# A change to a kernel

A Trainium2 kernel in raw Bass. Each change is traced through the code before it is run; then its result is given, and at the end why.

## The inputs

From the reference program:

~~~python
kernel_name = 'mk_cond_resid_d4_seqx_r8_6dbbe5'
~~~

The reference program's inputs, by name, type and shape:

~~~text
x: float32 [32, 32, 256]
cond_2048: float32 [32, 256]
L0_cond_coupling: float32 [256, 256]
L0_cond_bias: float32 [256]
L1_cond_W_ih: float32 [256, 768]
L1_cond_W_hh: float32 [256, 768]
L1_cond_b_ih: float32 [768]
L1_cond_b_hh: float32 [768]
L3_cond_rms_weight: float32 [256]
L3_cond_Wk: float32 [256, 256]
L3_cond_Wo: float32 [256, 256]
L3_cond_ln_gamma: float32 [256]
L3_cond_ln_beta: float32 [256]
~~~

## The kernel

This version passes the check below. Parts that the changes do not touch are left out, as marked.

~~~python
from contextlib import ExitStack
import numpy as np
import concourse.bass as bass
from concourse import mybir
F32 = mybir.dt.float32
BF16 = mybir.dt.bfloat16
F16 = mybir.dt.float16
I32 = mybir.dt.int32
ALU = mybir.AluOpType
ACT = mybir.ActivationFunctionType
AX_X = mybir.AxisListType.X
P = 128
B, T, N = 32, 32, 256
R = N // P
J = 4
W = R * B
TILES = B // 4
FIRST = 3
MIDDLE = 10
PEEL = 3
NBLK = 8
EPS = 1e-6
DT, EPSN, ALPHA, BETA, CLAMP = 0.01, 0.08, 0.7, 0.8, 20.0
C = 0.5 * DT
SHIFT = ALPHA / BETA
def stage_coefficients():
    e = np.eye(5)
    p, q1, q2, q3, q4 = e
    a = EPSN * C
    p2 = p + a * (q1 - BETA * p)
    p3 = p + a * (q2 - BETA * p2)
    p4 = p + 2 * a * (q3 - BETA * p3)
    pn = p + a / 3 * ((q1 - BETA * p) + 2 * (q2 - BETA * p2) + 2 * (q3 - BETA * p3) + (q4 - BETA * p4))
    l3 = q1 - C * p2
    l4 = q1 - 2 * C * p3
    lf = (-q1 + q2 + 2 * q3 + q4) / 3 - C / 3 * p4
    return l3, l4, lf, pn
L3C, L4C, LFC, PNC = (tuple(float(v) for v in x) for x in stage_coefficients())
PU = PNC[4]
RATE = {1: C, 2: C, 3: 2 * C, 4: C / 3}
LINEAR = {1: (-C, 0.0), 2: L3C, 3: L4C, 4: LFC}
ONTO = [(1, 0), (2, 0), (2, 1), (3, 0), (3, 1), (3, 2), (4, 0), (4, 1), (4, 2), (4, 3)]
def share(s, k):
    return LINEAR[s][k] / RATE[s] * (PU if k == 0 else 1.0)
K_ID, K_FEAT, K_IND, K_BD, K_HALF, K_END = 0, 128, 130, 162, 178, 182
# ... lines 46 to 60 left out
def build(nc, x, cond, cond_t, coup_t, l0_bias, w_ih, w_hh, gate_b, rms_w, wk_t, wo_t, gamma, beta, konst, kbsel, out):
    with ExitStack() as ctx:
        def sb(name, shape, dt=F32):
            return ctx.enter_context(nc.sbuf_tensor(name, shape, dt))
        def ps(name, shape, dt=F32):
            return ctx.enter_context(nc.psum_tensor(name, shape, dt))
        def sem(name):
            return ctx.enter_context(nc.semaphore(name))
        kon = sb("kon", [P, K_END])
        bselw = sb("bselw", [P, P])
        bselb = sb("bselb", [P, P], BF16)
        coup = sb("coup", [P, R, N])
        condT = sb("condT", [P, W])
# ... lines 74 to 89 left out
        bsrc = sb("bsrc", [8, N])
        bres = sb("bres", [8, N])
        bprt = sb("bprt", [8, N], BF16)
        bmov = sb("bmov", [P, N], BF16)
        x1 = sb("x1", [P, 2, W])
        hT = sb("hT", [P, W])
# ... lines 96 to 141 left out
        p_l0 = ps("p_l0", [P, 512])
        p_gru = [ps(f"p_gru{i}", [P, 512]) for i in range(2)]
        p_x = ps("p_x", [P, 512])
        p_x3 = ps("p_x3", [P, 4, 2, N])
        scratch = nc.dram_tensor("grid_scratch", [B, N], F32, kind="Internal").ap()
        ident = kon[:, K_ID:K_ID + P]
        ld_coup, ld_cond, ld_kon = sem("ld_coup"), sem("ld_cond"), sem("ld_kon")
        ld_grid, ld_ih, ld_hh, ld_bias, ld_att, ld_kb = sem("ld_grid"), sem("ld_ih"), sem("ld_hh"), sem("ld_bias"), sem("ld_att"), sem("ld_kb")
        ld_first, ld_x = sem("ld_first"), sem("ld_x")
        ld_ix = [sem(f"ld_ix{h}") for h in range(8)]
        zeroed, grid_step, grid_ready, grid_out = sem("zeroed"), sem("grid_step"), sem("grid_ready"), sem("grid_out")
        dbias_ready, drv_ready = sem("dbias_ready"), sem("drv_ready")
        part_ready, rest_ready, bias_ready, bias_act, qk_ready = sem("part_ready"), sem("rest_ready"), sem("bias_ready"), sem("bias_act"), sem("qk_ready")
        q_ready, q_kept, clipped, t_ready = sem("q_ready"), sem("q_kept"), sem("clipped"), sem("t_ready")
        sq_ready, g3_ready, base_ready, coupled = sem("sq_ready"), sem("g3_ready"), sem("base_ready"), sem("coupled")
        acc_done, p_ready, p_next, p_shown, onto_ready = sem("acc_done"), sem("p_ready"), sem("p_next"), sem("p_shown"), sem("onto_ready")
        z1_ready, z2_ready, z34_ready = sem("z1_ready"), sem("z2_ready"), sem("z34_ready")
        x1_ready, x2_ready, x2_last, zh_ready = sem("x1_ready"), sem("x2_ready"), sem("x2_last"), sem("zh_ready")
        gate_psum, rz_ready, zg_ready, zc_ready, n_ready = sem("gate_psum"), sem("rz_ready"), sem("zg_ready"), sem("zc_ready"), sem("n_ready")
        rn_ready, pre_ready, un_ready, hB_ready, hT_ready = (
            sem("rn_ready"), sem("pre_ready"), sem("un_ready"), sem("hB_ready"), sem("hT_ready"))
        first_act = sem("first_act")
        h0_ready, un_last, hB_last = sem("h0_ready"), sem("un_last"), sem("hB_last")
        dist_ready, hat_ready, mix_pool, mix_dve = sem("dist_ready"), sem("hat_ready"), sem("mix_pool"), sem("mix_dve")
        x3_psum, x3_act, x3_dve, x3b_ready = sem("x3_psum"), sem("x3_act"), sem("x3_dve"), sem("x3b_ready")
        blk_psum, blk_ready, blkT_psum, blkT_ready = sem("blk_psum"), sem("blk_ready"), sem("blkT_psum"), sem("blkT_ready")
        key_psum, val_psum, val_ready, ss_ready, sc_ready, ms_ready, rs_ready, score_ready = (
            sem("key_psum"), sem("val_psum"), sem("val_ready"), sem("ss_ready"), sem("sc_ready"), sem("ms_ready"),
            sem("rs_ready"), sem("score_ready"))
        soft_step, exp_ready, attw_ready, y_psum = sem("soft_step"), sem("exp_ready"), sem("attw_ready"), sem("y_psum")
        stat_done, mv_ready, var_ready, rstd_ready, nbias_ready, nrm_act, nrm_dve, gam_pool, y_pool, y_dve, stored = (
            sem("stat_done"), sem("mv_ready"), sem("var_ready"), sem("rstd_ready"), sem("nbias_ready"), sem("nrm_act"), sem("nrm_dve"),
            sem("gam_pool"), sem("y_pool"), sem("y_dve"), sem("stored"))
        q_of = {1: q1, 2: q2, 3: q3, 4: q4}
        bank = {s: p_x3[:, s % 2, 0, 0:W] for s in range(1, 5)}
# ... lines 177 to 182 left out
        SELF = {2: -C, 3: -2 * C, 4: -(C / 3 + LFC[4])}
        SOFT = 7
        def add_identity(engine, queue, b):
            queue.wait_ge(hat_ready, (b + 1) * R)
            diag = hat[:, b * R * N:(b + 1) * R * N].rearrange("p (r q n) -> p (r q) n", r=R, n=P)[:, 0:R * R:R + 1, :]
            return engine.tensor_tensor(diag, diag, ident.rearrange("p (o n) -> p o n", o=1).broadcast_to([P, R, P]), ALU.add)
        block = ctx.enter_context(nc.Block())
        @block.sync
        def _(sp):
            sp.dma_start(coup[:, :, :], coup_t).then_inc(ld_coup, 16)
            sp.dma_start(lb[:, :], l0_bias).then_inc(ld_cond, 16)
            sp.dma_start(xT[:, 0:FIRST, :], x[:, 0:FIRST, :]).then_inc(ld_first, 16)
            sp.dma_start(bsrc[:, :], gate_b).then_inc(ld_bias, 16)
            sp.dma_start(bselw[:, :], kbsel).then_inc(ld_kb, 16)
            sp.dma_start(wih[:, :, :, :], w_ih).then_inc(ld_ih, 16)
            sp.dma_start(whh[:, :, :, :], w_hh).then_inc(ld_hh, 16)
            sp.dma_start(xT[:, FIRST:T, :], x[:, FIRST:T, :]).then_inc(ld_x, 16)
            sp.wait_ge(grid_ready, 1)
            sp.dma_start(scratch.rearrange("b (q f) -> (b q) f", f=64), gridx[:, :]).then_inc(grid_out, 16)
            sp.wait_ge(grid_out, 16)
            flat = scratch.rearrange("b n -> (b n)")
            for h in range(8):
                seg = B * N // 8
                if h:
                    sp.wait_ge(q_kept, 4 * (4 * h - 2))
                sp.dma_start(ixb[:, seg * h:seg * (h + 1)],
                             flat[seg * h:seg * (h + 1)].partition_broadcast(P)).then_inc(ld_ix[h], 16)
            sp.dma_start(wkT[:, :, :], wk_t).then_inc(ld_att, 16)
            sp.dma_start(woT[:, :, :], wo_t).then_inc(ld_att, 16)
            sp.dma_start(rmsb[:, :], rms_w.partition_broadcast(P)).then_inc(ld_att, 16)
            sp.dma_start(gam[:, :], gamma.partition_broadcast(P)).then_inc(ld_att, 16)
            sp.dma_start(bet[:, :], beta.partition_broadcast(P)).then_inc(ld_att, 16)
            sp.dma_start(qvb[:, :], cond[1, :].partition_broadcast(P)).then_inc(ld_att, 16)
            for g in (0, 1, 4, 5):
                if g < 2:
                    sp.wait_ge(y_pool, g + 1)
                else:
                    sp.wait_ge(y_dve, g + 1)
                sp.dma_start(out[4 * g:4 * g + 4, :, :].rearrange("b t n -> (b t) n"), yout[:, g, :]).then_inc(stored, 16)
            sp.wait_ge(stored, 16 * TILES)
        @block.scalar
        def _(act):
            act.dma_start(condT[:, :], cond_t).then_inc(ld_cond, 16)
            act.dma_start(kon[:, :], konst).then_inc(ld_kon, 16)
            act.dma_start(gridn[:, :], cond.rearrange("b (q f) -> (b q) f", f=64)).then_inc(ld_grid, 16)
            def show_p(t):
                if t:
                    act.wait_ge(p_next, t)
                else:
                    act.wait_ge(p_ready, 1)
                nc.scalar.copy(pu_psum, pu[:, :]).then_inc(p_shown, 1)
            def first_drive(i):
                act.wait_ge(ld_first, 16)
                act.wait_ge(dbias_ready, 1)
                for r in range(R):
                    ins = nc.scalar.activation(drv[:, 0:FIRST, i, 32 * r:32 * r + 32], xT[:, 0:FIRST, 32 * r:32 * r + 32], ACT.Identity,
                                               bias=dbias[:, i, r:r + 1], scale=1.0 / share(i + 1, 0))
                ins.then_inc(first_act, 1)
            def hat_dist(b, r):
                nc.scalar.activation(dist[:, r, :], ixb[:, bass.ds(b * N, N)], ACT.Abs,
                                     bias=kon[:, K_FEAT + r:K_FEAT + r + 1]).then_inc(dist_ready, 1)
            def hat_weight(b, r):
                act.wait_ge(dist_ready, b * R + (r + 1))
                nc.scalar.activation(hat[:, bass.ds(b * R * N + r * N, N)], dist[:, r, :], ACT.Relu,
                                     bias=1.0, scale=-1.0).then_inc(hat_ready, 1)
            def bias_part(n):
                if n == 0:
                    act.wait_ge(zeroed, 2)
                    act.wait_ge(ld_bias, 16)
                    nc.scalar.copy(bmov[0:8, :], bsrc[:, :]).then_inc(part_ready, 1)
                else:
                    act.wait_ge(rest_ready, 1)
                    nc.scalar.copy(bprt[:, :], bres[:, :]).then_inc(part_ready, 1)
                    nc.scalar.copy(bmov[32:40, :], bres[:, :]).then_inc(bias_act, 1)
            def gate_rz(u):
                act.wait_ge(gate_psum, u + 1)
                nc.scalar.activation(rz[:, :, :].rearrange("p g f -> p (g f)"), p_gru[u_parity[0]][:, 64:192],
                                     ACT.Tanh, scale=0.5).then_inc(rz_ready, 1)
                act.wait_ge(rz_ready, u + 1)
                nc.scalar.activation(zg[:, :], rz[:, 1, :], ACT.Copy, bias=0.5, scale=0.5).then_inc(zg_ready, 1)
                nc.scalar.activation(zc[:, :], rz[:, 1, :], ACT.Copy, bias=-0.5, scale=0.5).then_inc(zc_ready, 1)
            def gate_n(u):
                act.wait_ge(pre_ready, u + 1)
                nc.scalar.activation(ng[:, :], pre[:, :], ACT.Tanh).then_inc(n_ready, 1)
            u_parity = [0]
            def step(t, network, gates, hats):
                u_parity[0] = t % 2
                for s in range(1, 5):
                    if network:
                        if t or s > 1:
                            act.wait_ge(q_ready, t * 4 + s - 1)
                        else:
                            act.wait_ge(ld_cond, 32)
                        src = q_psum if t or s > 1 else condT[:, :]
                        nc.scalar.activation(t_full[:, :], src, ACT.Tanh).then_inc(t_ready, 1)
                        nc.scalar.activation(sq_psum, src, ACT.Square, scale=(RATE[s] / 3) ** 0.5).then_inc(sq_ready, 1)
                    if t == 0 and s == 1:
                        first_drive(2)
                        first_drive(3)
                    if s == 1:
                        if network:
                            show_p(t)
                        if gates:
                            gate_rz(t - 2)
                    if t == 0 and s == 1:
                        bias_part(0)
                    if t == 0 and s == 3:
                        bias_part(1)
                    if s == 4 and t == 0:
                        act.wait_ge(ld_kb, 16)
                        nc.scalar.copy(bselb[:, :], bselw[:, :]).then_inc(bias_act, 1)
                    if s == 2:
                        if gates:
                            gate_n(t - 2)
                        if hats:
                            if (t - PEEL) % 4 == 0:
                                act.wait_ge(ld_ix[(t - PEEL) // 4], 16)
                            hat_dist(t - PEEL, 0)
                    if s == 3:
                        if hats:
                            hat_weight(t - PEEL, 0)
                            hat_dist(t - PEEL, 1)
                    if s == 4:
                        if hats:
                            hat_weight(t - PEEL, 1)
            for t in range(PEEL):
                step(t, True, t >= 2, False)
            for t in range(PEEL, T):
                step(t, True, True, True)
            def hat_batch(b):
                act.wait_ge(hat_ready, b * R)
                hat_dist(b, 0)
                hat_dist(b, 1)
                hat_weight(b, 0)
                hat_weight(b, 1)
            step(T, False, True, False)
            hat_batch(T - 3)
            act.wait_ge(hat_ready, (T - 2) * R)
            hat_dist(T - 2, 0)
            step(T + 1, False, True, False)
            hat_dist(T - 2, 1)
            hat_weight(T - 2, 0)
            hat_weight(T - 2, 1)
            hat_batch(T - 1)
            def sampled(g):
                act.wait_ge(x3_psum, g + 1)
                nc.scalar.copy(x3[:, g, :], p_x3[:, g % 4, g // 4, :]).then_inc(x3_act, 1)
            def keys(h):
                act.wait_ge(blkT_psum, h + 1)
                nc.scalar.copy(blkT[:, h, :, :].rearrange("p c n -> p (c n)"), p_l0[:, h * N:h * N + N]).then_inc(blkT_ready, 1)
            def squares(h):
                act.wait_ge(key_psum, h + 1)
                nc.scalar.activation(junk[:, h, 0, :], p_gru[h][:, 0:N], ACT.Square, scale=N ** -0.5,
                                     accum_out=ss[:, h:h + 1]).then_inc(ss_ready, 1)
                act.wait_ge(val_psum, h + 1)
                nc.scalar.copy(val[:, h, :], p_gru[1 - h][:, N:2 * N]).then_inc(val_ready, 1)
            def exps(h):
                act.wait_ge(soft_step, SOFT * h + 3)
                nc.scalar.activation(soft[:, h, 2, :], soft[:, h, 1, :], ACT.Exp).then_inc(exp_ready, 1)
            def norms(m):
                act.wait_ge(nbias_ready, m // 2 + 1)
                for g in (2 * m, 2 * m + 1):
                    nc.scalar.activation(nrm[:, g, :], p_x3[:, g % 4, g // 4, :], ACT.Identity, bias=nbias[:, g:g + 1],
                                         scale=rstd[:, g:g + 1]).then_inc(nrm_act, 1)
            def block_sums(h):
                act.wait_ge(blk_psum, h + 1)
                nc.scalar.copy(blk[:, h, :], p_x[:, 0:N]).then_inc(blk_ready, 1)
            sampled(0)
            sampled(2)
# ... lines 352 to 363 left out
            for n, g in enumerate((2, 3, 6, 7)):
                act.wait_ge(y_dve, n + 1)
                act.dma_start(out[4 * g:4 * g + 4, :, :].rearrange("b t n -> (b t) n"), yout[:, g, :]).then_inc(stored, 16)
        @block.tensor
        def _(pe):
            def inject(s, k, source, first):
                for j in range(J):
                    nc.tensor.matmul(bank[s][32 * j:32 * j + 32, :], onto[:, ONTO.index((s, k)), 32 * j:32 * j + 32], source,
                                     start=first, stop=False, skip_group_check=True)
            def couple(s):
                for rm in range(R):
                    for rnn in range(R):
                        for j in range(J):
                            ins = nc.tensor.matmul(bank[s][32 * j:32 * j + 32, 32 * rnn:32 * rnn + 32],
                                                   coup[:, rm, P * rnn + 32 * j:P * rnn + 32 * j + 32], t_full[:, 32 * rm:32 * rm + 32],
                                                   start=False, stop=rm == R - 1, skip_group_check=True)
                ins.then_inc(coupled, 1)
            def gate_bias(par):
                nc.tensor.matmul(p_gru[par][:, 0:N], bselb[:, :], bmov[:, :], start=True, stop=False, skip_group_check=True)
            def gate_x(par, r):
                for j in range(J):
                    nc.tensor.matmul(p_gru[par][32 * j:32 * j + 32, 0:192], x1[:, par, 32 * r:32 * r + 32],
                                     wih[:, r, j, :], start=False, stop=False, skip_group_check=True)
            def gate_h(par, r):
                for j in range(J):
                    ins = nc.tensor.matmul(p_gru[par][32 * j:32 * j + 32, 64:256], hT[:, 32 * r:32 * r + 32],
                                           whh[:, r, j, :], start=False, stop=(r == R - 1),
                                           skip_group_check=True)
                if r == R - 1:
                    ins.then_inc(gate_psum, 1)
            def keep_warm(bank, count):
                for _ in range(count):
                    nc.tensor.matmul(bank, bselb[:, :], bmov[:, :], start=True, stop=True, skip_group_check=True)
            def step(t, later, products, par):
                pe.wait_ge(z1_ready, t + 1)
                if later:
                    pe.wait_ge(q_kept, t * 4 - 1)
                inject(1, 0, z[:, 0, :], True)
                pe.wait_ge(t_ready, t * 4 + 1)
                couple(1)
                pe.wait_ge(z2_ready, t + 1)
                pe.wait_ge(clipped, t + 1)
                if later:
                    pe.wait_ge(q_kept, t * 4)
                inject(2, 0, z[:, 1, :], True)
                inject(2, 1, q1[:, :], False)
                if products:
                    pe.wait_ge(x1_ready, t)
                    gate_x(par, 0)
                pe.wait_ge(t_ready, t * 4 + 2)
                couple(2)
                pe.wait_ge(z34_ready, t + 1)
                pe.wait_ge(q_kept, t * 4 + 1)
                inject(3, 0, z[:, 2, :], True)
                inject(3, 1, q1[:, :], False)
                inject(3, 2, q2[:, :], False)
                if products:
                    gate_x(par, 1)
                pe.wait_ge(t_ready, t * 4 + 3)
                couple(3)
                pe.wait_ge(q_kept, t * 4 + 2)
                inject(4, 0, z[:, 3, :], True)
                inject(4, 1, q1[:, :], False)
                inject(4, 2, q2[:, :], False)
                inject(4, 3, q3[:, :], False)
                if products:
                    pe.wait_ge(hT_ready, t)
                    gate_h(par, 0)
                pe.wait_ge(t_ready, t * 4 + 4)
                couple(4)
                if products:
                    gate_h(par, 1)
                    gate_bias(1 - par)
            def last_products(par):
                pe.wait_ge(x1_ready, T)
                gate_x(par, 0)
                gate_x(par, 1)
                pe.wait_ge(hT_ready, T)
                gate_h(par, 0)
                gate_h(par, 1)
            pe.wait_ge(ld_coup, 16)
            pe.wait_ge(onto_ready, 1)
            step(0, False, False, 1)
            pe.wait_ge(bias_ready, 1)
            pe.wait_ge(bias_act, 2)
            gate_bias(0)
            pe.wait_ge(ld_ih, 16)
            pe.wait_ge(ld_hh, 16)
            with pe.Fori(1, T - 1, 2) as t:
                step(t, True, True, 0)
                step(t + 1, True, True, 1)
            step(T - 1, True, True, 0)
            last_products(1)
            pe.wait_ge(ld_att, 16 * 6)
            pe.wait_ge(q_ready, 4 * T)
            def sample(g):
                if g < 7:
                    pe.wait_ge(mix_pool, 4 * g + 4)
                else:
                    pe.wait_ge(mix_pool, T - PEEL)
                    pe.wait_ge(mix_dve, PEEL)
                if g >= 4:
                    pe.wait_ge(x3_dve if g % 2 else x3_act, (g - 4) // 2 + 1)
                for r in range(R):
                    for j in range(J):
                        b = 4 * g + j
                        ins = nc.tensor.matmul(p_x3[32 * j:32 * j + 32, g % 4, g // 4, :], x2[:, r, b, :],
                                               hat[:, (b * R + r) * N:(b * R + r + 1) * N],
                                               start=(r == 0 and g < 4), stop=(r == R - 1), skip_group_check=True)
                ins.then_inc(x3_psum, 1)
            def block_sums(h):
                if h == 1:
                    pe.wait_ge(blk_ready, 1)
                for g in range(4 * h, 4 * h + 4):
                    pe.wait_ge(x3_dve if g % 2 else x3_act, g // 2 + 1)
                    j = g % 4
                    ins = nc.tensor.matmul(p_x[32 * j:32 * j + 32, 0:N], kon[:, K_IND:K_IND + 32],
                                           x3[:, g, :], start=True, stop=True, skip_group_check=True)
                ins.then_inc(blk_psum, 1)
            def turn(h):
                pe.wait_ge(blk_ready, h + 1)
                for c in range(2):
                    c0 = (h * 2 + c) * P
                    ins = nc.tensor.transpose(p_l0[:, c0:c0 + P], blk[:, h, P * c:P * c + P], ident)
                ins.then_inc(blkT_psum, 1)
            def keys(h):
                pe.wait_ge(blkT_ready, h + 1)
                if h == 1:
                    pe.wait_ge(val_ready, 1)
                for c in range(2):
                    ins = nc.tensor.matmul(p_gru[h][:, 0:N], blkT[:, h, c, :], wkT[:, c, :], start=(c == 0), stop=(c == 1),
                                           skip_group_check=True)
                ins.then_inc(key_psum, 1)
            def values(h):
                if h == 1:
                    pe.wait_ge(sc_ready, 1)
                for c in range(2):
                    ins = nc.tensor.matmul(p_gru[1 - h][:, N:2 * N], blkT[:, h, c, :], woT[:, c, :], start=(c == 0), stop=(c == 1),
                                           skip_group_check=True)
                ins.then_inc(val_psum, 1)
            def attend(h):
                pe.wait_ge(val_ready, h + 1)
                for g in range(4):
                    if g % 2 == 0:
                        pe.wait_ge(attw_ready, 2 * h + g // 2 + 1)
                    if h == 1:
                        pe.wait_ge(nrm_act if g < 2 else nrm_dve, g % 2 + 1)
                    nc.tensor.matmul(p_x3[:, g, h, :], attw[:, h, P * g:P * g + P], val[:, h, :], start=False, stop=True,
                                     skip_group_check=True).then_inc(y_psum, 1)
            keep_warm(p_x3[:, 3, 0, :], 24)
            pe.wait_ge(ld_kon, 16)
# ... lines 515 to 525 left out
            block_sums(1)
            turn(1)
            keep_warm(p_x[:, 0:N], 4)
            keys(1)
            attend(0)
            values(1)
            keep_warm(p_l0[:, 0:N], 12)
            attend(1)
        @block.gpsimd
        def _(pool):
            nc.gpsimd.memset(bmov[:, :], 0.0).then_inc(zeroed, 1)
            nc.gpsimd.memset(score[:, :, :], 0.0).then_inc(zeroed, 1)
            pool.wait_ge(ld_cond, 32)
            nc.gpsimd.tensor_scalar(pu[:, :], condT[:, :], -SHIFT, 1.0 / PU, ALU.add, ALU.mult).then_inc(p_ready, 1)
            def drive_bias(i):
                ins = nc.gpsimd.tensor_scalar(dbias[:, i, :], lb[:, :], -SHIFT, 1.0 / share(i + 1, 0), ALU.add, ALU.mult)
                return ins
            def drive(first, last, i, r):
                nc.gpsimd.tensor_scalar(drv[:, first:last, i, 32 * r:32 * r + 32], xT[:, first:last, 32 * r:32 * r + 32],
                                        1.0 / share(i + 1, 0), dbias[:, i, r:r + 1], ALU.mult, ALU.add).then_inc(drv_ready, 1)
            def bias_rest(source, part, out_ap, signal):
                pool.wait_ge(part_ready, part)
                nc.gpsimd.tensor_tensor(out_ap, source, (bmov[0:8, :], bprt[:, :])[part - 1], ALU.subtract).then_inc(signal, 1)
            def z1(t):
                nc.gpsimd.tensor_tensor(z[:, 0, :], drv[:, t, 0, :], pu[:, :], ALU.add).then_inc(z1_ready, 1)
            def z2(t):
                nc.gpsimd.tensor_tensor(z[:, 1, :], drv[:, t, 1, :], pu[:, :], ALU.add).then_inc(z2_ready, 1)
            def z34(t):
                both = pu[:, :].rearrange("p (o w) -> p o w", o=1).broadcast_to([P, 2, W])
                nc.gpsimd.tensor_tensor(z[:, 2:4, :], drv[:, t, 2:4, :], both, ALU.add).then_inc(z34_ready, 1)
            def first_drive(i):
                pool.wait_ge(dbias_ready, 1)
                drive(0, FIRST, i, 0)
                drive(0, FIRST, i, 1)
                pool.wait_ge(drv_ready, 2 * i + 2)
            def x_plus_q(t):
                if t > 2:
                    pool.wait_ge(x2_ready, t - 2)
                pool.wait_ge(clipped, t + 1)
                nc.gpsimd.tensor_tensor(x1[:, (t - 1) % 2, :], xT[:, t - 1, :], q1[:, :], ALU.add).then_inc(x1_ready, 1)
            def step(t, inputs, gates):
                if t:
                    z2(t)
                    if inputs:
                        x_plus_q(t)
                    pool.wait_ge(coupled, 4 * t)
                    z34(t)
                if t == 0:
                    bias_rest(bsrc[:, :], 1, bres[:, :], rest_ready)
                    pool.wait_ge(rest_ready, 1)
                    bias_rest(bres[:, :], 2, bmov[64:72, :], bias_ready)
                    pool.wait_ge(bias_ready, 1)
                if gates:
                    keep(t)
                if t == 1:
                    pool.wait_ge(ld_x, 16)
                if t in (1, 2):
                    for i in (2 * t - 2, 2 * t - 1):
                        for r in range(R):
                            drive(FIRST, MIDDLE, i, r)
                    pool.wait_ge(drv_ready, 4 + 4 * t)
                if 3 <= t < MIDDLE:
                    drive(MIDDLE, T, (t - 3) // R, (t - 3) % R)
                if t == MIDDLE - 1:
                    drive(MIDDLE, T, 3, 1)
                    pool.wait_ge(drv_ready, 20)
                if t > PEEL:
                    if t == PEEL + 1:
                        pool.wait_ge(ld_kon, 16)
                    add_identity(nc.gpsimd, pool, t - PEEL - 1).then_inc(mix_pool, 1)
                if gates:
                    mix(t)
                if t < T - 1:
                    pool.wait_ge(p_next, t + 1)
                    z1(t + 1)
            def keep(t):
                u = t - 2
                pool.wait_ge(zg_ready, u + 1)
                if u == 0:
                    pool.wait_ge(h0_ready, 1)
                elif u <= T - 2:
                    pool.wait_ge(hB_ready, u)
                else:
                    pool.wait_ge(hB_last, 1)
                nc.gpsimd.tensor_tensor(zh[:, :], zg[:, :], hB[:, :], ALU.mult).then_inc(zh_ready, 1)
                if t < T:
                    pool.wait_ge(zc_ready, u + 1)
                    pool.wait_ge(n_ready, u + 1)
                    nc.gpsimd.tensor_tensor(un[:, :], zc[:, :], ng[:, :], ALU.mult).then_inc(un_ready, 1)
                    pool.wait_ge(zh_ready, u + 1)
                    pool.wait_ge(un_ready, u + 1)
                    nc.gpsimd.tensor_tensor(hB[:, :], zh[:, :], un[:, :], ALU.subtract).then_inc(hB_ready, 1)
            def mix(t):
                pool.wait_ge(hT_ready, t)
                nc.gpsimd.tensor_tensor(x2[:, :, :, bass.ds(t - 2, 1)],
                                        x1[:, t % 2, :].rearrange("p (r b o) -> p r b o", r=R, o=1),
                                        hT[:, :].rearrange("p (r b o) -> p r b o", r=R, o=1), ALU.add).then_inc(x2_ready, 1)
            for i in range(3):
                drive_bias(i)
            drive_bias(3).then_inc(dbias_ready, 1)
            pool.wait_ge(p_ready, 1)
            pool.wait_ge(ld_first, 16)
            first_drive(0)
            z1(0)
            first_drive(1)
            z2(0)
            pool.wait_ge(first_act, 2)
            z34(0)
            pool.wait_ge(ld_grid, 16)
            nc.gpsimd.tensor_scalar(gridn[:, :], gridn[:, :], 1.0, 0.5 * (N - 1), ALU.add, ALU.mult).then_inc(grid_step, 1)
            pool.wait_ge(grid_step, 1)
            nc.gpsimd.tensor_scalar(gridx[:, :], gridn[:, :], 0.0, float(N - 1), ALU.max, ALU.min).then_inc(grid_ready, 1)
            for t in range(T):
                step(t, t >= 1, t >= 2)
            x_plus_q(T)
            keep(T)
            add_identity(nc.gpsimd, pool, T - PEEL - 1).then_inc(mix_pool, 1)
            mix(T)
            keep(T + 1)
            pool.wait_ge(ld_att, 16 * 6)
            nc.gpsimd.tensor_tensor(qk[:, :], rmsb[:, :], qvb[:, :], ALU.mult).then_inc(qk_ready, 1)
            def shifted(g):
                pool.wait_ge(x3_dve if g % 2 else x3_act, g // 2 + 1)
                nc.gpsimd.tensor_tensor(x3b[:, g, :], x3[:, g, :], bet[:, :], ALU.add).then_inc(x3b_ready, 1)
            def key_rms(h):
                pool.wait_ge(ms_ready, h + 1)
                nc.gpsimd.tensor_tensor(rs[:, h:h + 1], ms[:, h:h + 1], kon[:, K_HALF:K_HALF + 1], ALU.pow).then_inc(rs_ready, 1)
            def deviation(m):
                two = slice(2 * m, 2 * m + 2)
                pool.wait_ge(var_ready, m + 1)
                nc.gpsimd.tensor_tensor(rstd[:, two], vare[:, two], kon[:, K_HALF:K_HALF + 2], ALU.pow).then_inc(rstd_ready, 1)
                if m % 2 == 0:
                    pool.wait_ge(rstd_ready, m + 1)
                    nc.gpsimd.tensor_tensor(nbias[:, two], nmean[:, two], rstd[:, two], ALU.mult).then_inc(nbias_ready, 1)
            def times_gamma(m):
                for g in (2 * m, 2 * m + 1):
                    pool.wait_ge(nrm_act, m + g % 2 + 1)
                    nc.gpsimd.tensor_tensor(nrm[:, g, :], nrm[:, g, :], gam[:, :], ALU.mult).then_inc(gam_pool, 1)
            def plus_shifted(m):
                for g in (2 * m, 2 * m + 1):
                    pool.wait_ge(gam_pool, g + 1)
                    nc.gpsimd.tensor_tensor(yout[:, g, :], nrm[:, g, :], x3b[:, g, :], ALU.add).then_inc(y_pool, 1)
            for g in range(4):
                shifted(g)
# ... lines 670 to 672 left out
            key_rms(1)
            deviation(0)
            times_gamma(0)
            deviation(1)
            plus_shifted(0)
            deviation(2)
            deviation(3)
            times_gamma(2)
        @block.vector
        def _(dve):
            dve.wait_ge(ld_cond, 32)
            nc.vector.tensor_copy(q1[:, :], condT[:, :]).then_inc(clipped, 1)
            nc.vector.tensor_copy(hT[:, :], condT[:, :]).then_inc(hT_ready, 1)
            nc.vector.transpose(hB[:, :], condT[:, :]).then_inc(h0_ready, 1)
            dve.wait_ge(ld_kon, 16)
            for n, (s, k) in enumerate(ONTO):
                ins = nc.vector.tensor_scalar(onto[:, n, :], ident, share(s, k), None, ALU.mult)
            ins.then_inc(onto_ready, 1)
            def cubic(t, s):
                dve.wait_ge(sq_ready, t * 4 + s)
                if s > 1:
                    dve.wait_ge(q_kept, t * 4 + s - 1)
                    nc.vector.scalar_tensor_tensor(out=g3[:, :], in0=sq_psum, scalar=SELF[s], in1=q_of[s][:, :], op0=ALU.add,
                                                   op1=ALU.mult).then_inc(g3_ready, 1)
                    return
# ... lines 698 to 704 left out
            def next_q(t, s):
                dve.wait_ge(coupled, t * 4 + s)
                if s == 1:
                    dve.wait_ge(base_ready, t + 1)
                else:
                    dve.wait_ge(g3_ready, t * 4 + s)
                other, sign = (base, ALU.add) if s == 1 else (g3, ALU.subtract)
                kept = q_of[s + 1][:, :] if s < 4 else q1_psum
                nc.vector.scalar_tensor_tensor(out=q_psum, in0=bank[s], scalar=RATE[s], in1=other[:, :], op0=ALU.mult,
                                               op1=sign).then_inc(q_ready, 1)
                nc.vector.scalar_tensor_tensor(out=kept, in0=bank[s], scalar=RATE[s], in1=other[:, :], op0=ALU.mult,
                                               op1=sign).then_inc(q_kept, 1)
            def clip(t):
                dve.wait_ge(q_kept, t * 4)
                nc.vector.tensor_scalar(q1[:, :], q1_psum, -CLAMP, CLAMP, ALU.max, ALU.min).then_inc(clipped, 1)
            def next_p(t):
                dve.wait_ge(acc_done, 4 * t + 4)
                nc.vector.tensor_scalar(pu[:, :], acc_psum, (-CLAMP - SHIFT) / PU, (CLAMP - SHIFT) / PU,
                                        ALU.max, ALU.min).then_inc(p_next, 1)
            def gather_p(t, k):
                if k == 1:
                    dve.wait_ge(p_shown, t + 1)
                    dve.wait_ge(clipped, t + 1)
                    old, scale = pu_psum, PU * PNC[0] / PNC[1]
                else:
                    dve.wait_ge(acc_done, 4 * t + k - 1)
                    dve.wait_ge(q_kept, 4 * t + k - 1)
                    old, scale = acc_psum, PNC[k - 1] / PNC[k]
                nc.vector.scalar_tensor_tensor(out=acc_psum, in0=old, scalar=scale, in1=q_of[k][:, :],
                                               op0=ALU.mult, op1=ALU.add).then_inc(acc_done, 1)
            def cell_rn(u, par):
                dve.wait_ge(rz_ready, u + 1)
                nc.vector.scalar_tensor_tensor(out=rn[:, :], in0=rz[:, 0, :], scalar=1.0, in1=p_gru[par][:, 192:256],
                                               op0=ALU.add, op1=ALU.mult).then_inc(rn_ready, 1)
            def cell_pre(u, par):
                dve.wait_ge(rn_ready, u + 1)
                nc.vector.scalar_tensor_tensor(out=pre[:, :], in0=rn[:, :], scalar=0.5, in1=p_gru[par][:, 0:64],
                                               op0=ALU.mult, op1=ALU.add).then_inc(pre_ready, 1)
            def cell_un(u):
                dve.wait_ge(n_ready, u + 1)
                nc.vector.scalar_tensor_tensor(out=un[:, :], in0=zg[:, :], scalar=-1.0, in1=ng[:, :], op0=ALU.add,
                                               op1=ALU.mult).then_inc(un_last, 1)
            def cell_t(u):
                if u < T - 2:
                    dve.wait_ge(hB_ready, u + 1)
                else:
                    dve.wait_ge(hB_last, u - (T - 3))
                nc.vector.transpose(hT[:, :], hB[:, :]).then_inc(hT_ready, 1)
            def cell_h(u):
                dve.wait_ge(un_last, u - (T - 3))
                dve.wait_ge(zh_ready, u + 1)
                nc.vector.tensor_tensor(hB[:, :], zh[:, :], un[:, :], ALU.subtract).then_inc(hB_last, 1)
            def step(t, gates):
                par = t % 2
                if t:
                    clip(t)
                cubic(t, 1)
                next_q(t, 1)
                if gates:
                    cell_rn(t - 2, par)
                gather_p(t, 1)
                if gates:
                    cell_pre(t - 2, par)
                cubic(t, 2)
                gather_p(t, 2)
                next_q(t, 2)
                gather_p(t, 3)
                cubic(t, 3)
                if gates:
                    cell_t(t - 2)
                next_q(t, 3)
                gather_p(t, 4)
                cubic(t, 4)
                if t < T - 1:
                    next_p(t)
                next_q(t, 4)
            for t in range(T):
                step(t, t >= 2)
            clip(T)
            for k in (T, T + 1):
                cell_rn(k - 2, k % 2)
                cell_pre(k - 2, k % 2)
                cell_un(k - 2)
                cell_h(k - 2)
                cell_t(k - 2)
            dve.wait_ge(x1_ready, T)
            dve.wait_ge(hT_ready, T + 1)
            nc.vector.tensor_tensor(x2[:, :, :, T - 1:T], x1[:, (T + 1) % 2, :].rearrange("p (r b o) -> p r b o", r=R, o=1),
                                    hT[:, :].rearrange("p (r b o) -> p r b o", r=R, o=1), ALU.add).then_inc(x2_last, 1)
            for b in range(T - PEEL, T):
                add_identity(nc.vector, dve, b).then_inc(mix_dve, 1)
            def sampled(g):
                dve.wait_ge(x3_psum, g + 1)
                nc.vector.tensor_copy(x3[:, g, :], p_x3[:, g % 4, g // 4, :]).then_inc(x3_dve, 1)
            def scores(h):
                dve.wait_ge(ss_ready, h + 1)
                nc.vector.tensor_scalar(ms[:, h:h + 1], ss[:, h:h + 1], EPS, None, ALU.add).then_inc(ms_ready, 1)
                dve.wait_ge(qk_ready, 1)
                nc.vector.tensor_tensor_reduce(out=junk[:, h, 1, :], in0=p_gru[h][:, 0:N], in1=qk[:, :], scale=1.0, scalar=0.0,
                                               op0=ALU.mult, op1=ALU.add, accum_out=sc[:, h:h + 1]).then_inc(sc_ready, 1)
            def scores_end(h):
                dve.wait_ge(zeroed, 2)
                dve.wait_ge(sc_ready, h + 1)
                dve.wait_ge(rs_ready, h + 1)
                nc.vector.tensor_tensor(score[:, h, 0:1], sc[:, h:h + 1], rs[:, h:h + 1], ALU.mult).then_inc(score_ready, 1)
            def four(ap):
                return ap.rearrange("p (b n) -> p b n", n=NBLK)
            def spread(ap):
                return ap.rearrange("p (b o) -> p b o", o=1).broadcast_to([P, 4, NBLK])
            def softmax_max(h):
                base_step = SOFT * h
                dve.wait_ge(score_ready, h + 1)
                nc.vector.transpose(soft[:, h, 0, :], score[:, h, :]).then_inc(soft_step, 1)
                dve.wait_ge(soft_step, base_step + 1)
                nc.vector.tensor_reduce(mx[:, h, 0, :], four(soft[:, h, 0, :]), AX_X, ALU.max).then_inc(soft_step, 1)
                dve.wait_ge(soft_step, base_step + 2)
                nc.vector.tensor_tensor(four(soft[:, h, 1, :]), four(soft[:, h, 0, :]), spread(mx[:, h, 0, :]),
                                        ALU.subtract).then_inc(soft_step, 1)
# ... lines 823 to 838 left out
            def stats(g):
                dve.wait_ge(y_psum, g + 1)
                nc.vector.bn_stats(st6[:, g, :], p_x3[:, g % 4, g // 4, :]).then_inc(stat_done, 1)
            def moments(m):
                dve.wait_ge(stat_done, 2 * m + 2)
                for g in (2 * m, 2 * m + 1):
                    ins = nc.vector.bn_aggr(mv[:, g, :], st6[:, g, :])
                ins.then_inc(mv_ready, 1)
            def shift(m):
                two = slice(2 * m, 2 * m + 2)
                dve.wait_ge(mv_ready, m + 1)
                if m % 2 == 0:
                    nc.vector.tensor_scalar(nmean[:, two], mv[:, two, 0], -1.0, None, ALU.mult)
                nc.vector.tensor_scalar(vare[:, two], mv[:, two, 1], EPS, None, ALU.add).then_inc(var_ready, 1)
            def centre(m):
                for g in (2 * m, 2 * m + 1):
                    nc.vector.scalar_tensor_tensor(out=nrm[:, g, :], in0=p_x3[:, g % 4, g // 4, :], scalar=mv[:, g, 0:1], in1=gam[:, :],
                                                   op0=ALU.subtract, op1=ALU.mult).then_inc(nrm_dve, 1)
            def finish(g):
                dve.wait_ge(rstd_ready, g // 2 + 1)
                dve.wait_ge(x3b_ready, g + 1)
                dve.wait_ge(nrm_dve, g // 4 * 2 + g % 2 + 1)
                nc.vector.scalar_tensor_tensor(out=yout[:, g, :], in0=nrm[:, g, :], scalar=rstd[:, g:g + 1],
                                               in1=x3b[:, g, :], op0=ALU.mult, op1=ALU.add).then_inc(y_dve, 1)
            def plus_shifted(m):
                for g in (2 * m, 2 * m + 1):
                    dve.wait_ge(x3b_ready, g + 1)
                    dve.wait_ge(gam_pool, g - 1)
                    nc.vector.tensor_tensor(yout[:, g, :], nrm[:, g, :], x3b[:, g, :], ALU.add).then_inc(y_dve, 1)
# ... lines 868 to 902 left out
def rows_on_partitions(w):
    return w.reshape(R, P, -1).transpose(1, 0, 2)
def gate_weights(w, gates):
    blocks = w.reshape(R, P, 3, R, J, 32)[:, :, gates]
    return blocks.transpose(1, 0, 4, 2, 3, 5).reshape(P, R, J, 192)
def gate_biases(b_ih, b_hh):
    bi = b_ih.reshape(3, R, J, 32).transpose(2, 0, 1, 3)
    bh = b_hh.reshape(3, R, J, 32).transpose(2, 0, 1, 3)
    rows = np.zeros((J, 2, 4, R, 32), np.float32)
    rows[:, 0, 0] = bi[:, 2]
    rows[:, 0, 1:3] = bi[:, 0:2]
    rows[:, 1, 1:4] = bh
    return rows.reshape(8, N)
# ... lines 916 to 934 left out
def kernel(**inputs):
    import concourse.bacc as _bacc
    from concourse.bass_utils import run_bass_kernel_spmd as _run
    nc = _bacc.Bacc("TRN2", target_bir_lowering=False, num_devices=1)
    arrays, args = {}, []
    for name, a in laid_out({n: np.asarray(a) for n, a in inputs.items()}):
        arrays[f"in_{name}_dram"] = a = np.ascontiguousarray(a)
        args.append(nc.dram_tensor(f"in_{name}_dram", a.shape, mybir.dt.from_np(a.dtype), kind="ExternalInput").ap())
    res = nc.dram_tensor("out_0_dram", (B, T, N), F32, kind="ExternalOutput").ap()
    build(nc, *args, res)
    r = _run(nc, [arrays], core_ids=[0])
    return r.results[0]["out_0_dram"]
~~~

## The check

Each version is built for the chip and then run in the instruction-level simulator with its race detector on. The run must end, and the outputs must be finite and agree with the reference within bounds. A version can fail by a data race, a semaphore race, a deadlock, NaN or inf, wrong values, a read of memory that it has not written, or a refusal by the build. The simulator fills memory that was never written with NaN and refuses most reads of bytes that still belong to an earlier tile. The race detector takes semaphore waits and drains, with what follows from them, as order. Queue order serves between TensorE's matmuls and transposes, except in the row-tile case below; on another engine it does not order a compute instruction's write after an earlier compute instruction's read, whatever the distance. It also counts as data races, when nothing orders them, two engines on one PSUM bank and 32-partition quadrant, reads included; two matmuls from different row tiles of one tiling mode into one bank and quadrant; and two Pool instructions in which different Q7 cores both read or both write the same 16 partitions, the cores being counted from each operand's start partition. A wait on an engine's compute instruction covers its earlier compute instructions. Most reads of SBUF or PSUM bytes last written under another tensor's name are refused, padding included.

## Change 1, to the kernel above

~~~diff
--- before.py
+++ after.py
@@ -160,7 +160,7 @@
         gate_psum, rz_ready, zg_ready, zc_ready, n_ready = sem("gate_psum"), sem("rz_ready"), sem("zg_ready"), sem("zc_ready"), sem("n_ready")
         rn_ready, pre_ready, un_ready, hB_ready, hT_ready = (
             sem("rn_ready"), sem("pre_ready"), sem("un_ready"), sem("hB_ready"), sem("hT_ready"))
-        first_act = sem("first_act")
+        first_act, warmed = sem("first_act"), sem("warmed")
         h0_ready, un_last, hB_last = sem("h0_ready"), sem("un_last"), sem("hB_last")
         dist_ready, hat_ready, mix_pool, mix_dve = sem("dist_ready"), sem("hat_ready"), sem("mix_pool"), sem("mix_dve")
         x3_psum, x3_act, x3_dve, x3b_ready = sem("x3_psum"), sem("x3_act"), sem("x3_dve"), sem("x3b_ready")
@@ -247,7 +247,7 @@
                                      bias=1.0, scale=-1.0).then_inc(hat_ready, 1)
             def bias_part(n):
                 if n == 0:
-                    act.wait_ge(zeroed, 2)
+                    act.wait_ge(warmed, 1)
                     act.wait_ge(ld_bias, 16)
                     nc.scalar.copy(bmov[0:8, :], bsrc[:, :]).then_inc(part_ready, 1)
                 else:
@@ -255,7 +255,7 @@
                     nc.scalar.copy(bprt[:, :], bres[:, :]).then_inc(part_ready, 1)
                     nc.scalar.copy(bmov[32:40, :], bres[:, :]).then_inc(bias_act, 1)
             def gate_rz(u):
-                act.wait_ge(gate_psum, u + 1)
+                act.wait_ge(gate_psum, u + 2)
                 nc.scalar.activation(rz[:, :, :].rearrange("p g f -> p (g f)"), p_gru[u_parity[0]][:, 64:192],
                                      ACT.Tanh, scale=0.5).then_inc(rz_ready, 1)
                 act.wait_ge(rz_ready, u + 1)
@@ -286,11 +286,10 @@
                             gate_rz(t - 2)
                     if t == 0 and s == 1:
                         bias_part(0)
+                        act.wait_ge(ld_kb, 16)
+                        nc.scalar.copy(bselb[:, :], bselw[:, :]).then_inc(bias_act, 1)
                     if t == 0 and s == 3:
                         bias_part(1)
-                    if s == 4 and t == 0:
-                        act.wait_ge(ld_kb, 16)
-                        nc.scalar.copy(bselb[:, :], bselw[:, :]).then_inc(bias_act, 1)
                     if s == 2:
                         if gates:
                             gate_n(t - 2)
@@ -394,22 +393,17 @@
             def keep_warm(bank, count):
                 for _ in range(count):
                     nc.tensor.matmul(bank, bselb[:, :], bmov[:, :], start=True, stop=True, skip_group_check=True)
-            def step(t, later, products, par):
+            def step(t, par):
                 pe.wait_ge(z1_ready, t + 1)
-                if later:
-                    pe.wait_ge(q_kept, t * 4 - 1)
                 inject(1, 0, z[:, 0, :], True)
                 pe.wait_ge(t_ready, t * 4 + 1)
                 couple(1)
                 pe.wait_ge(z2_ready, t + 1)
                 pe.wait_ge(clipped, t + 1)
-                if later:
-                    pe.wait_ge(q_kept, t * 4)
                 inject(2, 0, z[:, 1, :], True)
                 inject(2, 1, q1[:, :], False)
-                if products:
-                    pe.wait_ge(x1_ready, t)
-                    gate_x(par, 0)
+                pe.wait_ge(x1_ready, t + 1)
+                gate_x(par, 0)
                 pe.wait_ge(t_ready, t * 4 + 2)
                 couple(2)
                 pe.wait_ge(z34_ready, t + 1)
@@ -417,8 +411,7 @@
                 inject(3, 0, z[:, 2, :], True)
                 inject(3, 1, q1[:, :], False)
                 inject(3, 2, q2[:, :], False)
-                if products:
-                    gate_x(par, 1)
+                gate_x(par, 1)
                 pe.wait_ge(t_ready, t * 4 + 3)
                 couple(3)
                 pe.wait_ge(q_kept, t * 4 + 2)
@@ -426,33 +419,29 @@
                 inject(4, 1, q1[:, :], False)
                 inject(4, 2, q2[:, :], False)
                 inject(4, 3, q3[:, :], False)
-                if products:
-                    pe.wait_ge(hT_ready, t)
-                    gate_h(par, 0)
+                pe.wait_ge(hT_ready, t + 1)
+                gate_h(par, 0)
                 pe.wait_ge(t_ready, t * 4 + 4)
                 couple(4)
-                if products:
-                    gate_h(par, 1)
-                    gate_bias(1 - par)
+                gate_h(par, 1)
+                gate_bias(1 - par)
             def last_products(par):
-                pe.wait_ge(x1_ready, T)
+                pe.wait_ge(x1_ready, T + 1)
                 gate_x(par, 0)
                 gate_x(par, 1)
-                pe.wait_ge(hT_ready, T)
+                pe.wait_ge(hT_ready, T + 1)
                 gate_h(par, 0)
                 gate_h(par, 1)
+            pe.wait_ge(zeroed, 1)
+            with pe.Fori(0, 4) as _:
+                for _ in range(8):
+                    nc.tensor.matmul(p_gru[1][:, 0:N], bmov[:, 0:P], bmov[:, :], start=True, stop=True, skip_group_check=True)
+            nc.tensor.matmul(p_gru[1][:, 0:N], bmov[:, 0:P], bmov[:, :], start=True, stop=False, skip_group_check=True).then_inc(warmed, 1)
             pe.wait_ge(ld_coup, 16)
             pe.wait_ge(onto_ready, 1)
-            step(0, False, False, 1)
-            pe.wait_ge(bias_ready, 1)
-            pe.wait_ge(bias_act, 2)
-            gate_bias(0)
-            pe.wait_ge(ld_ih, 16)
-            pe.wait_ge(ld_hh, 16)
-            with pe.Fori(1, T - 1, 2) as t:
-                step(t, True, True, 0)
-                step(t + 1, True, True, 1)
-            step(T - 1, True, True, 0)
+            with pe.Fori(0, T, 2) as t:
+                step(t, 1)
+                step(t + 1, 0)
             last_products(1)
             pe.wait_ge(ld_att, 16 * 6)
             pe.wait_ge(q_ready, 4 * T)
@@ -535,6 +524,7 @@
         def _(pool):
             nc.gpsimd.memset(bmov[:, :], 0.0).then_inc(zeroed, 1)
             nc.gpsimd.memset(score[:, :, :], 0.0).then_inc(zeroed, 1)
+            nc.gpsimd.memset(x1[:, 1, :], 0.0).then_inc(zeroed, 1)
             pool.wait_ge(ld_cond, 32)
             nc.gpsimd.tensor_scalar(pu[:, :], condT[:, :], -SHIFT, 1.0 / PU, ALU.add, ALU.mult).then_inc(p_ready, 1)
             def drive_bias(i):
@@ -571,10 +561,13 @@
                     pool.wait_ge(coupled, 4 * t)
                     z34(t)
                 if t == 0:
-                    bias_rest(bsrc[:, :], 1, bres[:, :], rest_ready)
                     pool.wait_ge(rest_ready, 1)
+                    pool.wait_ge(grid_ready, 1)
                     bias_rest(bres[:, :], 2, bmov[64:72, :], bias_ready)
                     pool.wait_ge(bias_ready, 1)
+                    pool.wait_ge(bias_act, 2)
+                    pool.wait_ge(ld_hh, 16)
+                    nc.gpsimd.tensor_copy(hT[:, :], condT[:, :]).then_inc(hT_ready, 2)
                 if gates:
                     keep(t)
                 if t == 1:
@@ -616,7 +609,7 @@
                     pool.wait_ge(un_ready, u + 1)
                     nc.gpsimd.tensor_tensor(hB[:, :], zh[:, :], un[:, :], ALU.subtract).then_inc(hB_ready, 1)
             def mix(t):
-                pool.wait_ge(hT_ready, t)
+                pool.wait_ge(hT_ready, t + 1)
                 nc.gpsimd.tensor_tensor(x2[:, :, :, bass.ds(t - 2, 1)],
                                         x1[:, t % 2, :].rearrange("p (r b o) -> p r b o", r=R, o=1),
                                         hT[:, :].rearrange("p (r b o) -> p r b o", r=R, o=1), ALU.add).then_inc(x2_ready, 1)
@@ -631,6 +624,10 @@
             z2(0)
             pool.wait_ge(first_act, 2)
             z34(0)
+            pool.wait_ge(ld_ih, 16)
+            pool.wait_ge(zeroed, 3)
+            nc.gpsimd.tensor_copy(x1[:, 0, :], x1[:, 1, :]).then_inc(x1_ready, 1)
+            bias_rest(bsrc[:, :], 1, bres[:, :], rest_ready)
             pool.wait_ge(ld_grid, 16)
             nc.gpsimd.tensor_scalar(gridn[:, :], gridn[:, :], 1.0, 0.5 * (N - 1), ALU.add, ALU.mult).then_inc(grid_step, 1)
             pool.wait_ge(grid_step, 1)
@@ -682,7 +679,6 @@
         def _(dve):
             dve.wait_ge(ld_cond, 32)
             nc.vector.tensor_copy(q1[:, :], condT[:, :]).then_inc(clipped, 1)
-            nc.vector.tensor_copy(hT[:, :], condT[:, :]).then_inc(hT_ready, 1)
             nc.vector.transpose(hB[:, :], condT[:, :]).then_inc(h0_ready, 1)
             dve.wait_ge(ld_kon, 16)
             for n, (s, k) in enumerate(ONTO):
@@ -787,8 +783,8 @@
                 cell_un(k - 2)
                 cell_h(k - 2)
                 cell_t(k - 2)
-            dve.wait_ge(x1_ready, T)
-            dve.wait_ge(hT_ready, T + 1)
+            dve.wait_ge(x1_ready, T + 1)
+            dve.wait_ge(hT_ready, T + 2)
             nc.vector.tensor_tensor(x2[:, :, :, T - 1:T], x1[:, (T + 1) % 2, :].rearrange("p (r b o) -> p r b o", r=R, o=1),
                                     hT[:, :].rearrange("p (r b o) -> p r b o", r=R, o=1), ALU.add).then_inc(x2_last, 1)
             for b in range(T - PEEL, T):
~~~

### Trace

1. The hunks in order:
 - New semaphore `warmed`.
 - ACT: `bias_part(0)` waits on `warmed` instead of `zeroed`. `gate_rz` waits for `gate_psum` u+2. The `bselb` copy moves from s=4 to s=1.
 - PE `step(t, par)`: the two `later` waits on `q_kept` go, the products run in every step, and the `x1_ready` and `hT_ready` thresholds become t+1.
 - PE prologue: 33 zero matmuls into `p_gru[1]`, no explicit waits on `bias_ready`, `bias_act`, `ld_ih`, `ld_hh`, and one loop `Fori(0, T, 2)`.
 - Pool: memset of `x1[:, 1, :]`, copy to `x1[:, 0, :]`, earlier first `bias_rest`, a `grid_ready` wait, and a `hT` copy with `then_inc(hT_ready, 2)`. `mix` waits t+1.
 - DVE: the `hT` copy is removed and the final waits become T+1 and T+2.

2. Counts of `gate_psum`. `gate_h(par, 1)` gives one increment per step, so steps 0..31 give 32 and `last_products` gives 33. ACT at t=2 has u=0 and waits for 2, which is the end of step 1. ACT at T+1=33 has u=31 and waits for 33. The extra increment of step 0 is absorbed exactly.

3. Parity. Before, odd steps used par 0 and even steps par 1. Now `step(t, 1)` takes even t and `step(t + 1, 0)` takes odd t. Step 31 uses par 0 and its `gate_bias(1)` prepares bank 1 for `last_products(1)`. `x_plus_q(t)` writes `x1[:, (t - 1) % 2, :]`: t=1 gives slot 0 for par 0, t=2 gives slot 1 for par 1. These agree.

4. Does the dummy product of step 0 damage a result? The last warm matmul writes zeros to columns 0:256 of `p_gru[1]` with `start=True`. Step 0 then adds 0 from `x1[:, 1, :]` and a real `whh` product. No printed reader uses bank 1 before step 1 ends with `gate_bias(1)`, whose `start=True` overwrites columns 0:256. By the Trainium skill's PSUM page, that flag clears the bank's bits and overwrites the written elements, so the dummy vanishes. Bank 0 gets `gate_bias(0)` at the end of step 0, before step 1 accumulates.

5. Counts of `x1_ready`. The copy gives 1 and `x_plus_q(t)` gives t+1. Step 0 waits 1, step 1 waits 2, step 31 waits 32, `last_products` and DVE wait 33, which `x_plus_q(T)` supplies.

6. Counts of `hT_ready`. The Pool copy gives 2 and `cell_t(u)` gives u+3. Step 0 waits 1 and step 1 waits 2, both met by the copy. Step 2 waits 3, which is `cell_t(0)`. `mix(2)` waits 3, `mix(32)` waits 33, `last_products` waits 33 (`cell_t(30)`), and DVE waits 34 (`cell_t(31)`). Two engines now raise it: could they swap? `cell_t(0)` waits for `hB_ready` 1, raised by Pool's `keep(2)` after the copy on the same queue, so the order is fixed. An increment of 2 on a compute instruction is unusual: the overview page of the Trainium skill lists compute semaphores as incremented by 1. `then_inc` takes a value as printed, but no printed line shows that the builder accepts 2, so this stays a small risk.

7. Does removing `q_kept` 4t-1 open bank 1 of `p_x3`? `bank[1]` and `bank[3]` share it. The last reader is `next_q(t-1, 3)`. PE waits `z1_ready` t+1. Pool's `z1(t)` follows `pool.wait_ge(p_next, t)`, and DVE issues `next_p(t-1)` after `next_q(t-1, 3)`. A wait on a compute instruction covers the engine's earlier compute instructions, so the reads are over. For t=31, `next_p(30)` is issued, since 30 < T-1. Closed.

8. Removing `q_kept` 4t concerns bank 0, shared by `bank[2]` and `bank[4]`. PE waits `clipped` t+1, and `clip(t)` begins with `dve.wait_ge(q_kept, t * 4)`. The initial copy to `q1` counts 1, so t+1 is exactly `clip(t)`. Closed.

9. Loaded operands. `wih`: Pool waits `ld_ih` 16 before the `x1` copy, and PE waits `x1_ready` 1. `whh`: Pool waits `ld_hh` 16 before the `hT` copy, and PE waits `hT_ready` 1 before `gate_h`. `bselb` and all parts of `bmov`: the same copy follows waits on `bias_ready` 1 and `bias_act` 2, and `gate_bias(0)` is issued after `gate_h`. ACT now raises `bias_act` first for `bselb`, then for `bmov[32:40]`, so 2 covers both.

10. `bmov` and the warm-up. PE waits `zeroed` 1; the first Pool memset is `bmov`. By the GPSIMD page each core runs its shares in turn and an instruction completes when all eight are done, so the first increment belongs to `bmov`. ACT writes `bmov[0:8]` after `warmed`, raised by the last warm matmul. ACT's `bmov[32:40]` follows on its queue after that wait, and Pool's `bmov[64:72]` follows `part_ready` from ACT. No write overtakes the reads. DVE's `zeroed` 2 still means `score`.

11. Pool core rule. `bias_rest(..., bmov[64:72, :])` has core 0 writing partitions 64 to 71, which core 4 wrote in earlier instructions. `rest_ready` no longer covers the grid operations, as the first `bias_rest` moved ahead of them. The added `pool.wait_ge(grid_ready, 1)` covers them. The following `bias_ready` wait separates it from the `hT` copy. Closed.

12. New `x1` and `hT` accesses. The copy of `x1[:, 1, :]` waits `zeroed` 3. `x_plus_q(1)` rewrites slot 0 after `clipped` 2, hence after `coupled` 4 and PE's `x1_ready` wait. `x_plus_q(2)` rewrites slot 1 after `clipped` 3, past PE's step 0 reads. `hT` copy reads `condT` after `ld_cond` 32. `cell_t(0)` rewrites `hT` after `hB_ready` 1, which descends through `n_ready`, `pre_ready`, `rz_ready` from `gate_psum` 2, after step 1's reads. Both copies are SBUF to SBUF on Pool, legal.

13. Deadlock in step 0? PE at `x1_ready` 1 needs Pool past `first_act` 2; ACT raises that after its first Tanh and Square. Pool's first `bias_rest` needs `part_ready` 1, behind `warmed`, which PE raised first. PE at `hT_ready` 1 needs Pool past `part_ready` 2 and `bias_act` 2. ACT raises these at s=3, needing `q_ready` 2, `coupled` 2 and `rest_ready` 1. `couple(2)` and `couple(3)` are issued before PE's `hT_ready` wait, and Pool's `p_next` wait comes after the copy. `ld_kb` is an unconditional early DMA. No cycle.

14. Remaining: the parts left out (lines 177 to 182, which place `q_psum` and others, and `cubic`) are not printed. Bank 1 of the gates was already written in even steps, so step 0 adds no new kind of sharing there. `Fori(0, 4)` relies on a default step, which is not shown.

15. No fault was found. The riskiest new access is `inject(1, ...)` into bank 1 without its own wait, closed by `pool.wait_ge(p_next, t + 1)` before `z1(t + 1)`. The residual doubt is the increment of 2. The forecast is a pass.

Verdict before the run: it passes the check (chance of passing: 87 in 100).

### Result

The version passed the check. It also gave the right result on a Trainium2 chip.

## Why change 1 passed

A near version failed with a data race:

~~~text
RaceCondition: Serialization hazard (Pool instruction with Q7 core 4 writing SBUF partitions 64-79 then Pool instruction with Q7 core 0 writing SBUF partitions 64-79): the earlier instruction is Pool instruction #24 and engine Pool is only synchronized with Pool instructions through #23 when the current instruction issues; two Q7 cores both reading, or both writing, the same 16 SBUF partitions at the same time can corrupt data and hang the Pool engine (seen on trn2 hardware). Make the Pool engine wait for the earlier instruction's completion before it issues the current one.
Earlier instruction:
[cut]
~~~

From that version to this one:

~~~diff
--- before.py
+++ after.py
@@ -563,4 +563,5 @@
                 if t == 0:
                     pool.wait_ge(rest_ready, 1)
+                    pool.wait_ge(grid_ready, 1)
                     bias_rest(bres[:, :], 2, bmov[64:72, :], bias_ready)
                     pool.wait_ge(bias_ready, 1)
~~~

The riskiest spot is the Pool write `bias_rest(bres[:, :], 2, bmov[64:72, :], bias_ready)`. Its output starts at partition 64, so Q7 core 0 writes there. A full-height Pool output starting at partition 0 has core 4 writing partitions 64-79.

The change moves the first `bias_rest` ahead of the two grid instructions. Before the change it came after them, so `pool.wait_ge(rest_ready, 1)` covered both. Now that wait covers only what precedes the grid work. `pool.wait_ge(grid_step, 1)` still covers the `gridn` write, but the `gridx` write is left open.

The near version lacked `pool.wait_ge(grid_ready, 1)`. Its message names core 4, then core 0, both writing 64-79, with instruction #24 unfinished and Pool synchronized through #23. The earlier instruction is the `gridx` one: it is the only Pool instruction between the `grid_step` wait and this write, it raises `grid_ready`, and that wait is the only difference.

The deciding rule comes from the check's text and the message: two Q7 cores must not both write the same 16 partitions unordered. The GPSIMD page agrees that consecutive Pool instructions are no barrier between cores.

The dropped `q_kept` waits are held by `z1_ready` through `p_next`, and by `clipped`.

The trace in hindsight. The forecast was right. Step 11 decided it: it saw that "`rest_ready` no longer covers the grid operations" after the move, and closed the gap with `grid_ready`. No step that bears on the verdict is false. The recounts hold: 33 warm matmuls, 33 `gate_psum` increments, `x1_ready` reaching 33 and `hT_ready` 34. Step 6's doubt about `then_inc(hT_ready, 2)` is settled by the passing run and the right result on the chip, and so is step 14's about the default step of `Fori(0, 4)`. Step 14 guessed that the left-out lines 177 to 182 place `q_psum`, and it lists `cubic` as not printed although its branch for `s > 1` is printed and only lines 698 to 704 are left out; the other conclusions use printed lines.

To carry over. When a Pool instruction is moved earlier, recheck which Pool instructions its completion wait still covers, especially before an operand that starts at a nonzero partition, such as `bmov[64:72, :]`.
